# A change to a kernel

A Trainium2 kernel in raw Bass. Each change is traced through the code before it is run; then its result is given, and at the end why.

## The inputs

From the reference program:

~~~python
kernel_name = 'mk_adaln_d1_jaxref_r8_11a09c'
~~~

The reference program's inputs, by name, type and shape:

~~~text
L0_attn_x: float32 [8, 1024, 128]
L0_attn_mask: int32 [4, 256]
L0_attn_Wq: float32 [128, 128]
L0_attn_bq: float32 [128]
L0_attn_Wk: float32 [128, 128]
L0_attn_bk: float32 [128]
L0_attn_Wv: float32 [128, 128]
L0_attn_bv: float32 [128]
L0_attn_Wo: float32 [128, 128]
L0_attn_bo: float32 [128]
L0_ffn_gate_w: float32 [8, 128]
L0_ffn_lb_bias: float32 [8]
L0_ffn_expert_gate_w: float32 [8, 64, 128]
L0_ffn_expert_up_w: float32 [8, 64, 128]
L0_ffn_expert_down_w: float32 [8, 128, 64]
L0_ffn_shared_gate_w: float32 [128, 128]
L0_ffn_shared_up_w: float32 [128, 128]
L0_ffn_shared_down_w: float32 [128, 128]
L0_c: float32 [8, 128]
L0_wmod: float32 [128, 768]
~~~

## The kernel

This version passes the check below. Parts that the changes do not touch are left out, as marked.

~~~python
from contextlib import ExitStack
import concourse.bass as bass
from concourse import mybir
F32 = mybir.dt.float32
BF16 = mybir.dt.bfloat16
ALU = mybir.AluOpType
ACT = mybir.ActivationFunctionType
AX_X = mybir.AxisListType.X
ts = bass.ts
P = 128
CPB = 8
HEADS, HD = 16, 8
HV = HD + 1
FV = HEADS * HV
# ... lines 15 to 18 left out
LN_EPS = 1e-5
def at(b, c, lag):
    while lag > c:
        b, c = b - 1, c + CPB
    return b, c - lag, b * CPB + (c - lag)
def adaln_block(nc, x_in, wq, bq, wk, bk, wv, bv, wo, bo, gate_w, lb_bias, eg_w, eu_w, ed_w,
                sg_w, su_w, sd_w, cond, wmod, out):
    B, S, D = x_in.shape
    E, I, _ = eg_w.shape
    NCH = B * S // P
# ... lines 29 to 31 left out
    with ExitStack() as ctx:
        def sb(name, shape, dt=F32):
            return ctx.enter_context(nc.sbuf_tensor(name, shape, dt))
        def bank(name):
            return ctx.enter_context(nc.psum_tensor(name, [P, 512], F32))
        def sem(name):
            return ctx.enter_context(nc.semaphore(name))
        x_all = sb("x_all", [P, XCH * P])
        h2T_all = sb("h2T_all", [P, NCH * P])
        w_qkv = sb("w_qkv", [P, 3 * P])
        w_o = sb("w_o", [P, P])
        w_o_ga = sb("w_o_ga", [P, P])
# ... lines 44 to 56 stand in the diff
        raw_d = sb("raw_d", [P, UNITS * P])
        raw_r = sb("raw_r", [E, D])
        gwT = sb("gwT", [P, UNITS, P])
        uwT = sb("uwT", [P, UNITS, P])
        dwT = sb("dwT", [P, UNITS, P])
        rwT = sb("rwT", [P, E])
        ident = sb("ident", [P, P])
        ident_b = sb("ident_b", [P, P], BF16)
        tri = sb("tri", [P, P])
        head_mask = sb("head_mask", [P, FV])
        pick = sb("pick", [E, UNITS - 1, 2, I], BF16)
        ones_b = sb("ones_b", [P, P], BF16)
        ones_f = sb("ones_f", [P, P])
# ... lines 70 to 87 stand in the diff
        xn2 = sb("xn2", [P, 2, P])
        hT = sb("hT", [P, 2, P])
        h2T_w = sb("h2T_w", [P, CPB, P])
        e_qk = sb("e_qk", [P, 2, 2 * P])
        qk = sb("qk", [P, 4, 2 * P])
# ... lines 93 to 98 stand in the diff
        nd = sb("nd", [P, FV])
        den = sb("den", [P, HEADS])
        rec = sb("rec", [P, HEADS])
        val = sb("val", [P, 2, P])
        valT = sb("valT", [P, 2, P])
        logits = sb("logits", [P, NCH * E])
        gl = [sb(f"gl{i}", [P, NCH * E]) for i in range(6)]
        gm = sb("gm", [P, 6, NCH])
        sel_m1 = sb("sel_m1", [P, NCH * E], BF16)
        sel_w = sb("sel_w", [P, CPB * E], BF16)
# ... lines 109 to 114 left out
        ps_t = bank("ps_t")
        ps_a = bank("ps_a")
        ps_q = bank("ps_q")
        ps_i = bank("ps_i")
        ps_s = bank("ps_s")
        ps_c = [bank(f"ps_c{k}") for k in range(3)]
        ps_g = [ps_t, ps_a]
        ps_u = [ps_q, ps_i]
        ps_o = [ps_s, ps_c[0]]
        x_loaded = [sem(f"x_loaded{b}") for b in range(B)]
# ... lines 125 to 154 stand in the diff
        def pair_cols(b, c):
            if isinstance(b, int):
                step_no = b * CPB + c
                return (0 if step_no + 2 < NCH else 2), (4 if step_no >= 6 else 2)
            return 0, 4
        def stat_before(pair):
            if isinstance(pair, int):
                return sum(2 if p < 4 or p > NCH // 2 else 4 for p in range(pair))
            return 4 * pair - 8
        def valid(n):
            return not isinstance(n, int) or 0 <= n < NCH
        def wait_count(eng, name, value, cap=None):
            if isinstance(value, int):
                if cap is not None:
                    value = min(value, cap)
                if value <= 0:
                    return
            eng.wait_ge(s[name], value)
        @block.sync
        def _(sp):
            def load(dst, src, done):
                sp.dma_start(dst, src).then_inc(done, 16)
            x_rows = x_in.rearrange("b (c p) d -> b p c d", p=P)
            out_rows = out.rearrange("b (t c p) d -> b t p c d", p=P, c=4)
            def x_batch(b):
                return x_all[:, ts(b, CPB * P)].rearrange("p (c d) -> p c d", d=D)
            load(x_batch(0), x_rows[0], x_loaded[0])
            load(cond_sb[:], cond, w_loaded)
            load(wmod_sb[:], wmod, w_loaded)
            for k, (w, b_) in enumerate(((wq, bq), (wk, bk), (wv, bv))):
# ... lines 185 to 191 stand in the diff
                load(raw[:, 0:UNITS - 1, :], we.rearrange("e i d -> (e i) d").rearrange("(u p) d -> p u d", p=P),
                     w2_loaded)
                load(raw[:, UNITS - 1, :], ws, w2_loaded)
            load(raw_d[:, 0:E * I].rearrange("h (e i) -> h e i", e=E), ed_w.rearrange("e h i -> h e i"), w2_loaded)
# ... lines 196 to 201 stand in the diff
                sp.dma_start(h2T_all[:, bass.ds(b * (CPB * P) + half * 512, 512)],
                             h2T_w[:, 4 * half:4 * half + 4, :]).then_inc(h2T_stored[half], 16)
            with sp.Fori(0, B) as b:
                for half in range(2):
                    store_h2T(b, half)
            with sp.Fori(0, B) as b:
                for t in range(2):
                    sp.wait_ge(s["fin_done"], 2 * b + t + 1)
                    sp.dma_start(out_rows[bass.ds(b, 1), t][0],
                                 x_all[:, bass.ds(b * (CPB * P) + t * 512, 512)]
                                 .rearrange("p (c d) -> p c d", d=D)).then_inc(out_stored, 16)
            for half in range(2):
                sp.wait_ge(h2T_stored[half], 16 * B)
            sp.wait_ge(out_stored, 16 * TILES)
        @block.gpsimd
        def _(pool):
            n = [0]
            def made(ins, wait=True):
                ins.then_inc(s["const_ident"], 1)
                n[0] += 1
                if wait:
                    pool.wait_ge(s["const_ident"], n[0])
            made(nc.gpsimd.memset(ident[:], 0.0))
            made(nc.gpsimd.affine_select(out=ident[:], in_=ident[:], compare_op=ALU.not_equal, fill=1.0,
                                         base=0, pattern=[[-1, P]], channel_multiplier=1))
            made(nc.gpsimd.tensor_copy(ident_b[:], ident[:]))
            made(nc.gpsimd.memset(tri[:], 1.0))
            made(nc.gpsimd.affine_select(out=tri[:], in_=tri[:], compare_op=ALU.is_ge, fill=0.0,
                                         base=0, pattern=[[1, P]], channel_multiplier=-1))
            hm = head_mask[:].rearrange("p (h m) -> p h m", m=HV)
            made(nc.gpsimd.memset(head_mask[:], 1.0))
            made(nc.gpsimd.affine_select(out=hm, in_=hm, compare_op=ALU.is_ge, fill=0.0,
                                         base=0, pattern=[[-HD, HEADS], [0, HV]], channel_multiplier=1))
            made(nc.gpsimd.affine_select(out=hm, in_=hm, compare_op=ALU.is_ge, fill=0.0,
                                         base=HD - 1, pattern=[[HD, HEADS], [0, HV]], channel_multiplier=-1))
            made(nc.gpsimd.memset(pick[:], -MASKED_OUT))
            made(nc.gpsimd.affine_select(out=pick[:], in_=pick[:], compare_op=ALU.is_equal, fill=0.0,
                                         base=0, pattern=[[2, UNITS - 1], [1, 2], [0, I]], channel_multiplier=-1))
            made(nc.gpsimd.iota(order[:], pattern=[[-1, E]], base=E, channel_multiplier=0,
# ... lines 241 to 246 stand in the diff
                    pool.wait_ge(s["elu_done"], n2 + 1)
                    pool.wait_ge(s["v_done"], n2 + 1)
                    if not isinstance(n2, int) or n2 >= 2:
                        pool.wait_ge(s["C_done"], 3 * n2 - 3)
                    k_b = qk[:, c2 % 4, P:2 * P].rearrange("p (h d o) -> p h d o", h=HEADS, o=1)
                    v_b = v_aug[:, c2 % 4].rearrange("p h (o m) -> p h o m", o=1)
                    shape = [P, HEADS, HD, HV]
# ... lines 254 to 259 stand in the diff
                for c in range(CPB):
                    step(b, c)
            for c in range(CPB):
                step(B, c)
        @block.tensor
        def _(pe):
            mm = nc.tensor.matmul
            pe.wait_ge(w_loaded, 160)
# ... lines 268 to 289 stand in the diff
                    if valid(n):
                        if k == 0:
                            pe.wait_ge(s["kv_done"], n + 1)
                        wait_count(pe, "qm_done", 3 * n - 2 + k)
                        h0, h1 = THIRDS[k]
                        w = HD * HV
                        mm(ps_c[k][:, 0:(h1 - h0) * w], tri[:], kv[:, c3 % 2, h0 * w:h1 * w],
# ... lines 297 to 299 left out
                if valid(m):
                    pe.wait_ge(s["valT_done"], m + 1)
                    pe.wait_ge(s["woga_done"], b5 + 1)
                    wait_count(pe, "elu_done", m + 4, NCH)
                    wait_count(pe, "v_done", m + 4, NCH)
                    if not valid(m + 3):
                        pe.wait_ge(s["x1_done"], m)
                    mm(ps_a[:, 0:P], ones_b[:], gabo_parts[:, ts(b5, D)], start=True, stop=False)
                    mm(ps_a[:, 0:P], valT[:, c5 % 2, :], w_o_ga[:], start=False, stop=True).then_inc(s["y_done"], 1)
                prefix(1)
                _, c0, a = at(b, c, 0)
                if valid(a):
                    pe.wait_ge(s["xn_done"], a + 1)
                    wait_count(pe, "hT_done", a)
                    wait_count(pe, "h2T_done", a - 7)
                    wait_count(pe, "logits_done", a - 8)
                    nc.tensor.transpose(ps_t[:, 0:P], xn[:, c0 % 2, :], ident[:]).then_inc(s["xnT_done"], 1)
# ... lines 317 to 323 stand in the diff
                        pe.wait_ge(s["qT_done"], n + 1)
                        pe.wait_ge(s["sbd_done"], 7 * b3 + c3)
                        wait_count(pe, "add_done", 7 * b3 + c3 - 1)
                        mm(ps_i[:, 0:FV], qT[:, c3 % 2, :], s_bd[:, (c3 - 1) % 2, :],
                           start=True, stop=True).then_inc(s["inter_done"], 1)
                _, c2, q = at(b, c, 2)
                if valid(q):
                    pe.wait_ge(s["elu_done"], q + 1)
                    wait_count(pe, "valT_done", q - 2)
                    wait_count(pe, "qT_done", q)
                    nc.tensor.transpose(ps_q[:, 0:P], qk[:, c2 % 4, 0:P], ident[:]).then_inc(s["qT_ps"], 1)
                _, c1, r = at(b, c, 1)
                if valid(r):
                    pe.wait_ge(s["hT_done"], r + 1)
                    wait_count(pe, "x1_done", r - 3)
# ... lines 339 to 344 left out
                if valid(v):
                    pe.wait_ge(s["norm_done"], v + 1)
                    wait_count(pe, "qT_done", v + 3, NCH)
                    if not valid(v + 2):
                        pe.wait_ge(s["valT_done"], v)
                    nc.tensor.transpose(ps_q[:, 0:P], val[:, c4 % 2, :], ident[:]).then_inc(s["valT_ps"], 1)
                _, c8, l = at(b, c, 8)
                _, c7, u = at(b, c, 7)
                if valid(l):
                    pe.wait_ge(s["h2T_done"], l + 1)
                    wait_count(pe, "hT_done", l + 9, NCH)
                    wait_count(pe, "logits_done", l)
                    mm(ps_t[:, 256:256 + E], h2T_w[:, c8, :], rwT[:], start=True, stop=True)\
                        .then_inc(s["logits_ps"], 1)
                if valid(u):
                    pe.wait_ge(s["xn2_done"], u + 1)
# ... lines 361 to 367 stand in the diff
                    step(b, c)
            for c in range(CPB):
                step(B, c)
            pe.wait_ge(s["qm_done"], 3 * NCH)
            pe.wait_ge(s["x1_done"], NCH)
            pe.wait_ge(s["add_done"], 7 * B)
            pe.wait_ge(s["sbd_done"], 7 * B)
            pe.wait_ge(w2_loaded, 128)
            for bank_, shared, raw in ((ps_c[0], 0, raw_g), (ps_c[1], 1, raw_u), (ps_c[2], 2, raw_d)):
                for u in range(UNITS):
                    src = raw[:, u, :] if raw is not raw_d else raw_d[:, ts(u, P)]
# ... lines 379 to 384 stand in the diff
                pe.wait_ge(s["selw_done"], b + 1)
                if not first:
                    pe.wait_ge(s["selT_done"], b)
                sel_ps = ps_q[:].bitcast(BF16)
# ... lines 389 to 394 stand in the diff
            pe.wait_ge(s["selT_done"], B)
            pe.wait_ge(s["gate_dve"], 25)
            pe.wait_ge(s["gate_act"], 5)
            def gate_up(b, i):
# ... lines 399 to 401 left out
                h2 = h2T_all[:, bass.ds(b * (CPB * P) + t * 512, 512)]
# ... lines 403 to 410 left out
                mm(ps_u[i % 2][:], uwT[:, u, :], h2, start=True, stop=True).then_inc(s["u_done"], 1)
            def down(b, i):
# ... lines 413 to 417 left out
                for j in range(4):
                    last = mm(ps_o[t][:, ts(j, P)], hid[:, i % 2, ts(j, P)], dwT[:, u, :],
                              start=(u == 0 and j == 0), stop=(u == UNITS - 1), skip_group_check=True)
                last.then_inc(s["down_done"], 1)
# ... lines 422 to 431 left out
                expert_row(b, False)
            expert_row(B - 1, True)
        @block.scalar
        def _(act):
# ... lines 436 to 457 stand in the diff
                    a_b, a_c, a = b + 1, 0, (b + 1) * CPB
                if isinstance(a, int) and a >= NCH:
                    return
                pair = b * 4 + c // 2
                act.wait_ge(s["ln_done"], pair + 1)
                wait_count(act, "xnT_done", a - 1)
                par, col = (c // 2) % 2, c % 2
                A(xn[:, a_c % 2, :], x_all[:, ts(a, P)], ACT.Identity, bias=nmr[:, par, col:col + 1],
                  scale=rstd[:, par, col:col + 1]).then_inc(s["xn_done"], 1)
            def step(b, c):
                _, c0, a = at(b, c, 0)
                if valid(a):
# ... lines 470 to 475 left out
                    A(hT[:, c0 % 2, :], ps_t[:, 0:P], ACT.Identity, bias=mod1[:, 0:1],
                      scale=mod1[:, 1:2]).then_inc(s["hT_done"], 1)
                _, c7, u = at(b, c, 7)
                if valid(u):
                    j = c7 % 2
                    pair = b * 4 + (c - 1) // 2 + 1 if c else b * 4
                    act.wait_ge(s["ln_done"], pair + 1)
                    wait_count(act, "xn2T_ps", u - 1)
                    par = pair_par(c)
                    A(xn2[:, j, :], x_all[:, ts(u, P)], ACT.Identity, bias=nmr[:, par, 2 + j:3 + j],
                      scale=rstd[:, par, 2 + j:3 + j]).then_inc(s["xn2_done"], 1)
                _, c2, q = at(b, c, 2)
                b2 = b - 1 if c < 2 else b
                if valid(q):
                    act.wait_ge(s["qT_ps"], q + 1)
                    bq_, cq_, _ = at(b, c, 4)
                    wait_count(act, "inter_done", 7 * bq_ + cq_)
                    A(qT[:, c2 % 2, :], ps_q[:, 0:P], ACT.Copy).then_inc(s["qT_done"], 1)
                _, c1, r = at(b, c, 1)
                if valid(r):
                    act.wait_ge(s["qkv_done"], r + 1)
                    bk_, ck_, old = at(b, c, 5)
                    wait_count(act, "ktv_done", 7 * bk_ + min(ck_ + 1, 7))
                    wait_count(act, "kv_done", r - 3)
                    A(v_aug[:, c1 % 4, :, 0:HD], ps_a[:, 2 * P:3 * P].rearrange("p (h m) -> p h m", m=HD),
# ... lines 501 to 506 stand in the diff
                    wait_count(act, "y_done", v - 1)
                    A(valT[:, c4 % 2, :], ps_q[:, 0:P], ACT.Copy).then_inc(s["valT_done"], 1)
                _, c8, l = at(b, c, 8)
                if valid(l):
                    act.wait_ge(s["logits_ps"], l + 1)
                    if valid(u):
                        act.wait_ge(s["xn2T_ps"], u + 1)
                    A(logits[:, ts(l, E)], ps_t[:, 256:256 + E], ACT.Copy).then_inc(s["logits_done"], 1)
                if valid(u):
                    b7, _, _ = at(b, c, 7)
                    if c7 == 0:
                        A(mod2[:], modT[:, 3:5, bass.ds(b7, 1)].rearrange("p k o -> p (k o)"), ACT.Copy)\
                            .then_inc(s["mod2_done"], 1)
                        act.wait_ge(s["mod2_done"], b7 + 1)
                    act.wait_ge(s["xn2T_ps"], u + 1)
                    if not isinstance(b7, int) or b7 > 0:
# ... lines 523 to 535 stand in the diff
                    step(b, c)
            for c in range(CPB):
                step(B, c)
            act.wait_ge(s["gate_pe"], 1)
            A(gwT[:, 0:4, :].rearrange("p u d -> p (u d)"), ps_c[0][:], ACT.Copy).then_inc(s["gate_act"], 1)
            A(uwT[:, 0:4, :].rearrange("p u d -> p (u d)"), ps_c[1][:], ACT.Copy).then_inc(s["gate_act"], 1)
            A(dwT[:, 4, :], ps_i[:, 256:384], ACT.Copy)
            A(gwT[:, 4, :], ps_i[:, 0:128], ACT.Copy)
            A(uwT[:, 4, :], ps_i[:, 128:256], ACT.Copy).then_inc(s["gate_act"], 1)
# ... lines 545 to 550 stand in the diff
            with act.Fori(0, B) as b:
                choice(b)
            def expert_row(b):
                for i in range(10):
# ... lines 555 to 558 left out
                    A(silu_g[:, i % 2, :], ps_g[i % 2][:], ACT.Silu).then_inc(s["silu_done"], 1)
# ... lines 560 to 563 left out
        def _(dve):
            V = nc.vector
            V.memset(neg1[:], -1.0)
            V.memset(ones_b[:], 1.0)
# ... lines 568 to 637 stand in the diff
                b3, c3, n = at(b, c, 3)
                if valid(n):
                    q = qk[:, c3 % 4, 0:P]
                    wait_count(dve, "red_done", n)
                    for k, (h0, h1) in enumerate(THIRDS):
                        dve.wait_ge(s["C_done"], 3 * n + k + 1)
                        rows = (h1 - h0) * HD
                        V.tensor_tensor(prod[:, h0 * HD * HV:h1 * HD * HV].rearrange("p (r m) -> p r m", m=HV),
                                        ps_c[k][:, 0:rows * HV].rearrange("p (r m) -> p r m", m=HV),
                                        q[:, h0 * HD:h1 * HD].rearrange("p (r o) -> p r o", o=1)
                                        .broadcast_to([P, rows, HV]), ALU.mult).then_inc(s["qm_done"], 1)
                b5, c5, m = at(b, c, 5)
                if valid(m):
                    dve.wait_ge(s["y_done"], m + 1)
                    V.tensor_tensor(x_all[:, ts(m, P)], ps_a[:, 0:P], x_all[:, ts(m, P)], ALU.add)\
                        .then_inc(s["x1_done"], 1)
                    if c5 == CPB - 1 and (is_reg or b < B):
                        V.tensor_tensor(w_o_ga[:], w_o[:], ga_bc[:, ts(b, D)], ALU.mult).then_inc(s["woga_done"], 1)
                pairs = c % 2 == 0 and (is_reg or no <= NCH + 4)
                if pairs:
                    lo, hi = pair_cols(b, c)
                    if hi == 4:
                        dve.wait_ge(s["x1_done"], no - 4)
# ... lines 661 to 673 stand in the diff
                    bo_, co_, old = at(b, c, 5)
                    wait_count(dve, "kv_done", r - 3)
                    wait_count(dve, "ktv_done", 7 * bo_ + min(co_ + 1, 7))
                    wait_count(dve, "qT_ps", r - 3)
                    V.scalar_tensor_tensor(out=qk[:, c1 % 4, :], in0=e_qk[:, c1 % 2, :], scalar=1.0,
                                           in1=ps_a[:, 0:2 * P], op0=ALU.min, op1=ALU.max).then_inc(s["elu_done"], 1)
                if valid(n):
                    src = red
                    dve.wait_ge(s["red_done"], n + 1)
                    if c3 > 0:
# ... lines 684 to 693 stand in the diff
                    V.tensor_scalar(den[:], num[:, :, HD], 1e-6, None, ALU.add).then_inc(s["den_done"], 1)
                    dve.wait_ge(s["den_done"], n + 1)
                    V.reciprocal(rec[:], den[:]).then_inc(s["rec_done"], 1)
                    dve.wait_ge(s["rec_done"], n + 1)
                    wait_count(dve, "valT_ps", n - 1)
# ... lines 699 to 713 stand in the diff
            for b in range(2, B):
                dve.wait_ge(x_loaded[b], 16)
            with dve.Fori(1, B) as b:
                for c in range(CPB):
                    step(b, c)
            for c in range(CPB):
                step(B, c)
            n = [0]
            def link(ins):
                ins.then_inc(s["gate_dve"], 1)
                n[0] += 1
                dve.wait_ge(s["gate_dve"], n[0])
# ... lines 726 to 729 left out
            row = [P, NCH, E]
            order_b = order[:].rearrange("p (o e) -> p o e", o=1).broadcast_to(row)
            dve.wait_ge(s["logits_done"], NCH)
            link(V.tensor_tensor(by_chunk(gl[0][:]), by_chunk(logits[:]),
                                 lb_bc[:].rearrange("p (o e) -> p o e", o=1).broadcast_to(row), ALU.add))
            dve.wait_ge(s["gate_act"], 4)
# ... lines 736 to 759 left out
            def choice(b):
                wait_count(dve, "selT_ps", b)
                V.tensor_copy(sel_w[:], sel_m1[:, ts(b, CPB * E)]).then_inc(s["selw_done"], 1)
            choice(0)
            dve.wait_ge(s["gate_pe"], 2)
            link(V.tensor_scalar(wmean[:, 0, :], ps_a[:, E:2 * E], 1.0, None, ALU.max))
            link(V.reciprocal(wmean[:, 1, :], wmean[:, 0, :]))
            link(V.tensor_tensor(wmean[:, 2, :], ps_a[:, 0:E], wmean[:, 1, :], ALU.mult))
            dve.wait_ge(s["gate_act"], 5)
            for u in range(UNITS - 1):
                for a in range(2):
                    rows = slice(a * I, (a + 1) * I)
                    last = V.tensor_scalar(dwT[rows, u, :], dwT[rows, u, :], wmean[rows, 2, 2 * u + a:2 * u + a + 1],
                                           None, ALU.mult)
# ... lines 774 to 779 stand in the diff
                V.tensor_tensor(ffn[:].rearrange("p (j d) -> p j d", d=D),
                                ps_o[t][:].rearrange("p (j d) -> p j d", d=D),
                                gb_bc[:, ts(b, D)].rearrange("p (o d) -> p o d", o=1).broadcast_to([P, 4, D]),
                                ALU.mult).then_inc(s["ffn_done"], 1)
                dve.wait_ge(s["ffn_done"], tile + 1)
                xs = x_all[:, bass.ds(b * (CPB * P) + t * 512, 512)]
                V.tensor_tensor(xs, xs, ffn[:], ALU.add).then_inc(s["fin_done"], 1)
# ... lines 787 to 825 left out
~~~

## The check

Each version is built for the chip and then run in the instruction-level simulator with its race detector on. The run must end, and the outputs must be finite and agree with the reference within bounds. A version can fail by a data race, a semaphore race, a deadlock, NaN or inf, wrong values, a read of memory that it has not written, or a refusal by the build. The simulator fills memory that was never written with NaN and refuses most reads of bytes that still belong to an earlier tile.

## Change 1, to the kernel above

~~~diff
--- before.py
+++ after.py
@@ -44,13 +44,15 @@
         wmod_sb = sb("wmod_sb", [P, 6 * D])
         cond_sb = sb("cond_sb", [B, D])
         condT = sb("condT", [P, 3, B])
-        condT_b = sb("condT_b", [P, B, P])
+        spread = sb("spread", [B, B, P])
         modT = sb("modT", [P, 6, B])
         mod1 = sb("mod1", [P, 2])
         mod2 = sb("mod2", [P, 2])
         ga_bc = sb("ga_bc", [P, B * D])
         gb_bc = sb("gb_bc", [P, B * D])
-        sgn_bc = sb("sgn_bc", [P, B * D])
+        g_raw = sb("g_raw", [B, 2 * D])
+        g_sgn = sb("g_sgn", [B, 2 * D])
+        g8 = sb("g8", [B, 2 * D])
         lb_bc = sb("lb_bc", [P, E])
         raw_g = sb("raw_g", [P, UNITS, D])
         raw_u = sb("raw_u", [P, UNITS, D])
@@ -70,18 +72,17 @@
         neg1 = sb("neg1", [P, 1])
         order = sb("order", [P, E])
         bias_row = sb("bias_row", [1, 3 * P])
-        bo_row = sb("bo_row", [1, P])
-        rest = sb("rest", [1, B * D])
+        bo_8 = sb("bo_8", [B, P])
+        rest = sb("rest", [B, 3 * P])
         bias_parts = sb("bias_parts", [P, 3 * P], BF16)
-        gabo_row = sb("gabo_row", [1, B * D])
+        gabo = sb("gabo", [B, D])
+        gabo_p = sb("gabo_p", [B, 3, D], BF16)
         gabo_parts = sb("gabo_parts", [P, B * D], BF16)
         st = sb("st", [P, 4, 6])
-        agg = sb("agg", [P, 4, 2])
+        agg = sb("agg", [P, 2, 4, 2])
+        half_m = sb("half_m", [P, 4])
         ve = sb("ve", [P, 4])
-        lnv = sb("lnv", [P, 4])
-        y0 = sb("y0", [P, 4])
-        nt1 = sb("nt1", [P, 4])
-        nt2 = sb("nt2", [P, 4])
+        neg_mean = sb("neg_mean", [P, 4])
         rstd = sb("rstd", [P, 2, 4])
         nmr = sb("nmr", [P, 2, 4])
         xn = sb("xn", [P, 2, P])
@@ -93,6 +94,7 @@
         v_aug = sb("v_aug", [P, 4, HEADS, HV])
         kv = sb("kv", [P, 2, KVW])
         qT = sb("qT", [P, 2, P])
+        s_full = sb("s_full", [P, FV])
         s_bd = sb("s_bd", [P, 2, FV])
         prod = sb("prod", [P, KVW])
         red = sb("red", [P, FV])
@@ -125,30 +127,31 @@
         w_loaded = sem("w_loaded")
         w2_loaded = sem("w2_loaded")
         out_stored = sem("out_stored")
-        names = """const_ident const_all dve_const setup_pe setup_act setup_dve
+        names = """const_ident const_all dve_const gabo_split setup_pe setup_act setup_dve
             xn_done xnT_done hT_done qkv_done v_done exp_done elu_done kv_done C_done qm_done red_done
-            qT_ps qT_done ktv_done sbd_done inter_done add_done den_done rec_done norm_done
-            valT_ps valT_done y_done x1_done woga_done stat_done agg_done ve_done rs_act newton ln_done
+            qT_ps qT_done ktv_done s_read sbd_done inter_done add_done den_done rec_done norm_done
+            valT_ps valT_done y_done x1_done woga_done stat_done agg_done ve_done rstd_done ln_done
             mod1_done mod2_done xn2_done xn2T_ps h2T_done logits_ps logits_done
-            gate_dve gate_act gate_pe selw_done selT_ps selT_done
+            gb_ps gb_done gate_dve gate_act gate_pe selw_done selT_ps selT_done
             g_done u_done silu_done hid_done down_done ffn_done fin_done""".split()
         s = {n: sem(n) for n in names}
+        gabo_moved = sem("gabo_moved")
         h2T_stored = [sem("h2T_stored0"), sem("h2T_stored1")]
-        def split_row(dve, parts, row, n, done, base):
+        def split_row(dve, part, row, rows, n, done, base):
             for k in range(3):
                 src = row if k == 0 else rest
-                nc.vector.tensor_copy(parts[32 * k:32 * k + 1, 0:n], src[0:1, 0:n]).then_inc(done, 1)
+                nc.vector.tensor_copy(part(k), src[0:rows, 0:n]).then_inc(done, 1)
                 dve.wait_ge(done, base + 2 * k + 1)
                 if k < 2:
-                    nc.vector.tensor_copy(hop[0:1, 0:n], parts[32 * k:32 * k + 1, 0:n]).then_inc(done, 1)
+                    nc.vector.tensor_copy(hop[0:rows, 0:n], part(k)).then_inc(done, 1)
                     dve.wait_ge(done, base + 2 * k + 2)
-                    nc.vector.tensor_tensor(rest[0:1, 0:n], src[0:1, 0:n], hop[0:1, 0:n],
+                    nc.vector.tensor_tensor(rest[0:rows, 0:n], src[0:rows, 0:n], hop[0:rows, 0:n],
                                             ALU.subtract).then_inc(s["rest_done"], 1)
                     rest_count[0] += 1
                     dve.wait_ge(s["rest_done"], rest_count[0])
         s["rest_done"] = sem("rest_done")
         rest_count = [0]
-        hop = sb("hop", [1, B * D])
+        hop = sb("hop", [B, 3 * P])
         block = ctx.enter_context(nc.Block())
         def pair_par(c):
             return ((c - 1) // 2 + 1) % 2 if c else 0
@@ -185,7 +188,7 @@
                 load(w_qkv[:, ts(k, P)], w, w_loaded)
                 load(bias_row[0:1, ts(k, P)], b_.rearrange("(a n) -> a n", a=1), w_loaded)
             load(w_o[:], wo, w_loaded)
-            load(bo_row[0:1, :], bo.rearrange("(a n) -> a n", a=1), w_loaded)
+            load(bo_8[:], bo.rearrange("(a n) -> a n", a=1).to_broadcast([B, P]), w_loaded)
             load(raw_r[:], gate_w, w2_loaded)
             load(lb_bc[:], lb_bias.rearrange("(a n) -> a n", a=1).to_broadcast([P, E]), w2_loaded)
             for raw, we, ws in ((raw_g, eg_w, sg_w), (raw_u, eu_w, su_w)):
@@ -196,6 +199,11 @@
             load(raw_d[:, E * I:], sd_w, w2_loaded)
             for b in range(1, B):
                 load(x_batch(b), x_rows[b], x_loaded[b])
+            sp.wait_ge(s["gabo_split"], 5)
+            sp.wait_ge(s["dve_const"], 2)
+            for k in range(3):
+                load(gabo_parts[32 * k:32 * k + 1, :].rearrange("o (b d) -> o b d", d=D), gabo_p[:, k, :],
+                     gabo_moved)
             def store_h2T(b, half):
                 _, _, last = at(b, 4 * half + 3, 0)
                 sp.wait_ge(s["h2T_done"], last + 1)
@@ -241,6 +249,21 @@
                                 allow_small_or_imprecise_dtypes=True))
             made(nc.gpsimd.memset(x_all[:, NCH * P:], 0.0))
             nc.gpsimd.memset(ones_f[:], 1.0).then_inc(s["const_all"], 1)
+            def norm_factors(pair, par, lo, hi):
+                if isinstance(pair, int) and pair == 0:
+                    pool.wait_ge(s["dve_const"], 2)
+                pool.wait_ge(s["agg_done"], stat_before(pair) + hi - lo)
+                nc.gpsimd.tensor_scalar(neg_mean[:, lo:hi], agg[:, par, lo:hi, 0], -1.0, None, ALU.mult)
+                nc.gpsimd.tensor_scalar(ve[:, lo:hi], agg[:, par, lo:hi, 1], LN_EPS, None, ALU.add)\
+                    .then_inc(s["ve_done"], 1)
+                pool.wait_ge(s["ve_done"], pair + 1)
+                wait_count(pool, "xn_done", 2 * pair - 2, NCH)
+                wait_count(pool, "xn2_done", 2 * pair - 10)
+                nc.gpsimd.tensor_tensor(rstd[:, par, lo:hi], ve[:, lo:hi], half_m[:, lo:hi], ALU.pow)\
+                    .then_inc(s["rstd_done"], 1)
+                pool.wait_ge(s["rstd_done"], pair + 1)
+                nc.gpsimd.tensor_tensor(nmr[:, par, lo:hi], neg_mean[:, lo:hi], rstd[:, par, lo:hi], ALU.mult)\
+                    .then_inc(s["ln_done"], 1)
             def step(b, c):
                 _, c2, n2 = at(b, c, 2)
                 if not isinstance(n2, int) or 0 <= n2 < NCH:
@@ -254,6 +277,16 @@
                     nc.gpsimd.tensor_tensor(kv[:, c2 % 2, :].rearrange("p (h d m) -> p h d m", h=HEADS, d=HD),
                                             k_b.broadcast_to(shape), v_b.broadcast_to(shape),
                                             ALU.mult).then_inc(s["kv_done"], 1)
+                b3, c3, n = at(b, c, 3)
+                if valid(n) and c3 < CPB - 1:
+                    pool.wait_ge(s["s_read"], 7 * b3 + c3 + 1)
+                    wait_count(pool, "inter_done", 7 * b3 + c3 - 1)
+                    nc.gpsimd.tensor_tensor(s_bd[:, c3 % 2, :], s_full[:], head_mask[:], ALU.mult)\
+                        .then_inc(s["sbd_done"], 1)
+                if c % 2 == 0 and (not isinstance(b, int) or b * CPB + c <= NCH + 4):
+                    lo, hi = pair_cols(b, c)
+                    norm_factors(b * 4 + c // 2 + 1, (c // 2 + 1) % 2, lo, hi)
+            norm_factors(0, 0, 0, 2)
             for c in range(CPB):
                 step(0, c)
             with pool.Fori(1, B) as b:
@@ -268,22 +301,22 @@
             pe.wait_ge(s["const_ident"], 2)
             nc.tensor.transpose(ps_t[:, 0:B], cond_sb[:], ident[0:B, 0:B]).then_inc(s["setup_pe"], 1)
             pe.wait_ge(s["setup_dve"], 3)
-            for k in range(6):
+            for k in (0, 1, 3, 4):
                 last = mm(ps_a[:, k * B:(k + 1) * B], wmod_sb[:, ts(k, D)], condT[:, 2, :], start=True, stop=True)
             last.then_inc(s["setup_pe"], 1)
-            pe.wait_ge(s["setup_dve"], 4)
-            for half in range(2):
-                for k, banks in ((2, (ps_q, ps_i)), (5, (ps_s, ps_c[0]))):
-                    for b in range(4):
-                        last = mm(banks[half][:, ts(b, D)], condT_b[:, 4 * half + b, :], wmod_sb[:, ts(k, D)],
-                                  start=True, stop=True)
+            for i, k in enumerate((2, 5)):
+                last = mm(ps_q[0:B, ts(i, D)], condT[:, 2, :], wmod_sb[:, ts(k, D)], start=True, stop=True)
             last.then_inc(s["setup_pe"], 1)
-            pe.wait_ge(w2_loaded, 128)
-            nc.tensor.transpose(ps_c[1][:, 0:E], raw_r[:], ident[0:E, 0:E]).then_inc(s["setup_pe"], 1)
-            pe.wait_ge(s["setup_act"], 4)
+            pe.wait_ge(s["setup_act"], 3)
             pe.wait_ge(s["const_all"], 1)
             pe.wait_ge(s["dve_const"], 1)
-            pe.wait_ge(s["setup_dve"], 11)
+            pe.wait_ge(s["setup_dve"], 10)
+            def spread_g(k, banks, ready):
+                for half in range(2):
+                    for b in range(4):
+                        last = mm(banks[half][:, ts(b, D)], spread[:, 4 * half + b, :], g8[:, ts(k, D)],
+                                  start=True, stop=True)
+                last.then_inc(ready, 1)
             def step(b, c):
                 b3, c3, n = at(b, c, 3)
                 def prefix(k):
@@ -317,7 +350,7 @@
                 prefix(2)
                 if valid(n):
                     if c3 < CPB - 1:
-                        wait_count(pe, "sbd_done", 7 * b3 + c3)
+                        wait_count(pe, "s_read", 7 * b3 + c3)
                         mm(ps_s[:, 0:FV], qk[:, c3 % 4, P:2 * P], v_aug[:, c3 % 4].rearrange("p h m -> p (h m)"),
                            start=(c3 == 0), stop=True, skip_group_check=True).then_inc(s["ktv_done"], 1)
                     if c3 > 0:
@@ -361,7 +394,17 @@
                     wait_count(pe, "hT_done", u + 8, NCH)
                     wait_count(pe, "h2T_done", u)
                     nc.tensor.transpose(ps_t[:, 128:256], xn2[:, c7 % 2, :], ident[:]).then_inc(s["xn2T_ps"], 1)
-            for c in range(CPB):
+            step(0, 0)
+            pe.wait_ge(s["setup_dve"], 14)
+            spread_g(0, (ps_i, ps_s), s["setup_pe"])
+            pe.wait_ge(w2_loaded, 128)
+            nc.tensor.transpose(ps_c[0][:, 0:E], raw_r[:], ident[0:E, 0:E]).then_inc(s["setup_pe"], 1)
+            step(0, 1)
+            step(0, 2)
+            pe.wait_ge(s["setup_act"], 4)
+            for c in range(3, CPB):
+                if c == 5:
+                    pe.wait_ge(gabo_moved, 48)
                 step(0, c)
             with pe.Fori(1, B) as b:
                 for c in range(CPB):
@@ -379,6 +422,7 @@
                     dst = bank_[:, ts(u, P)] if u < 4 else ps_i[:, ts(shared, P)]
                     last = nc.tensor.transpose(dst, src, ident[:])
             last.then_inc(s["gate_pe"], 1)
+            spread_g(1, (ps_s, ps_q), s["gb_ps"])
             pe.wait_ge(s["gate_dve"], 21)
             mm(ps_a[:, 0:2 * E], ones_f[:], tot[:], start=True, stop=True).then_inc(s["gate_pe"], 1)
             def choice(b, first):
@@ -389,6 +433,7 @@
                 for j in range(CPB):
                     last = nc.tensor.transpose(sel_ps[0:E, ts(j, P)], sel_w[:, ts(j, E)], ident_b[:])
                 last.then_inc(s["selT_ps"], 1)
+            pe.wait_ge(s["gb_done"], 1)
             choice(0, True)
             with pe.Fori(1, B) as b:
                 choice(b, False)
@@ -436,22 +481,14 @@
             A = nc.scalar.activation
             act.wait_ge(s["setup_pe"], 1)
             act.wait_ge(s["dve_const"], 1)
-            A(lnv[:, 0:1], neg1[:], ACT.Ln, scale=-1.0).then_inc(s["setup_act"], 1)
             A(condT[:, 0, :], ps_t[:, 0:B], ACT.Exp, scale=-1.0).then_inc(s["setup_act"], 1)
             act.wait_ge(s["setup_pe"], 2)
-            A(modT[:].rearrange("p k b -> p (k b)"), ps_a[:, 0:6 * B], ACT.Copy).then_inc(s["setup_act"], 1)
-            act.wait_ge(s["setup_pe"], 4)
-            A(rwT[:], ps_c[1][:, 0:E], ACT.Copy)
-            A(ga_bc[:, 0:512], ps_q[:], ACT.Copy)
-            A(ga_bc[:, 512:1024], ps_i[:], ACT.Copy)
-            A(gb_bc[:, 0:512], ps_s[:], ACT.Copy)
-            A(gb_bc[:, 512:1024], ps_c[0][:], ACT.Copy).then_inc(s["setup_act"], 1)
-            act.wait_ge(s["setup_dve"], 5)
-            def norm_act(n_pair, lo, hi):
-                act.wait_ge(s["ve_done"], n_pair + 1)
-                A(lnv[:, lo:hi], ve[:, lo:hi], ACT.Ln).then_inc(s["rs_act"], 1)
-                act.wait_ge(s["rs_act"], 2 * n_pair + 1)
-                A(y0[:, lo:hi], lnv[:, lo:hi], ACT.Exp, scale=-0.5).then_inc(s["rs_act"], 1)
+            A(modT[:, 0:2, :].rearrange("p k b -> p (k b)"), ps_a[:, 0:2 * B], ACT.Copy)
+            A(modT[:, 3:5, :].rearrange("p k b -> p (k b)"), ps_a[:, 3 * B:5 * B], ACT.Copy)\
+                .then_inc(s["setup_act"], 1)
+            act.wait_ge(s["setup_pe"], 3)
+            A(g_raw[:], ps_q[0:B, 0:2 * D], ACT.Copy).then_inc(s["setup_act"], 1)
+            act.wait_ge(s["setup_dve"], 4)
             def xn1(b, c):
                 a_b, a_c, a = b, c, b * CPB + c
                 if c == CPB:
@@ -501,6 +538,11 @@
                       ACT.Copy).then_inc(s["v_done"], 1)
                     wait_count(act, "elu_done", r - 1)
                     A(e_qk[:, c1 % 2, :], ps_a[:, 0:2 * P], ACT.Exp, bias=neg1[:]).then_inc(s["exp_done"], 1)
+                b3, c3, n = at(b, c, 3)
+                if valid(n) and c3 < CPB - 1:
+                    act.wait_ge(s["ktv_done"], 7 * b3 + c3 + 1)
+                    wait_count(act, "sbd_done", 7 * b3 + c3)
+                    A(s_full[:], ps_s[:, 0:FV], ACT.Copy).then_inc(s["s_read"], 1)
                 _, c4, v = at(b, c, 4)
                 if valid(v):
                     act.wait_ge(s["valT_ps"], v + 1)
@@ -523,13 +565,14 @@
                         act.wait_ge(h2T_stored[c7 // 4], b7 * 16)
                     A(h2T_w[:, c7, :], ps_t[:, 128:256], ACT.Identity, bias=mod2[:, 0:1],
                       scale=mod2[:, 1:2]).then_inc(s["h2T_done"], 1)
-                if c % 2 == 0 and (not isinstance(b, int) or b * CPB + c <= NCH + 4):
-                    lo, hi = pair_cols(b, c)
-                    norm_act(b * 4 + c // 2 + 1, lo, hi)
                 xn1(b, c + 1)
-            norm_act(0, 0, 2)
             xn1(0, 0)
-            for c in range(CPB):
+            step(0, 0)
+            act.wait_ge(s["setup_pe"], 5)
+            A(ga_bc[:, 0:512], ps_i[:], ACT.Copy)
+            A(ga_bc[:, 512:1024], ps_s[:], ACT.Copy)
+            A(rwT[:], ps_c[0][:, 0:E], ACT.Copy).then_inc(s["setup_act"], 1)
+            for c in range(1, CPB):
                 step(0, c)
             with act.Fori(1, B) as b:
                 for c in range(CPB):
@@ -545,6 +588,9 @@
             act.wait_ge(s["gate_dve"], 1)
             A(gl[1][:], gl[0][:], ACT.Exp, scale=-1.0).then_inc(s["gate_act"], 1)
             A(dwT[:, 0:4, :].rearrange("p u d -> p (u d)"), ps_c[2][:], ACT.Copy).then_inc(s["gate_act"], 1)
+            act.wait_ge(s["gb_ps"], 1)
+            A(gb_bc[:, 0:512], ps_s[:], ACT.Copy)
+            A(gb_bc[:, 512:1024], ps_q[:], ACT.Copy).then_inc(s["gb_done"], 1)
             def choice(b):
                 act.wait_ge(s["selT_ps"], b + 1)
                 A(selT[:, ts(b, CPB * P)], ps_q[0:E, :].bitcast(BF16), ACT.Copy).then_inc(s["selT_done"], 1)
@@ -568,70 +614,13 @@
             V.memset(v_aug[:], 1.0)
             V.memset(bias_parts[:], 0.0)
             V.memset(gabo_parts[:], 0.0).then_inc(s["dve_const"], 1)
-            dve.wait_ge(s["setup_act"], 2)
-            V.tensor_scalar(condT[:, 0, :], condT[:, 0, :], 1.0, None, ALU.add).then_inc(s["setup_dve"], 1)
-            dve.wait_ge(s["setup_dve"], 1)
-            V.reciprocal(condT[:, 1, :], condT[:, 0, :]).then_inc(s["setup_dve"], 1)
-            dve.wait_ge(s["setup_dve"], 2)
-            V.tensor_tensor(condT[:, 2, :], ps_t[:, 0:B], condT[:, 1, :], ALU.mult).then_inc(s["setup_dve"], 1)
-            dve.wait_ge(s["setup_dve"], 3)
-            V.tensor_copy(condT_b[:], condT[:, 2, :].rearrange("p (b o) -> p b o", o=1).broadcast_to([P, B, P]))\
-                .then_inc(s["setup_dve"], 1)
-            dve.wait_ge(s["setup_act"], 3)
-            V.tensor_scalar(modT[:, 1, :], modT[:, 1, :], 1.0, None, ALU.add)
-            V.tensor_scalar(modT[:, 4, :], modT[:, 4, :], 1.0, None, ALU.add)\
-                .then_inc(s["setup_dve"], 1)
-            V.tensor_scalar(bias_row[0:1, 0:2 * P], bias_row[0:1, 0:2 * P], 1.0, None, ALU.add)\
-                .then_inc(s["setup_dve"], 1)
-            dve.wait_ge(s["setup_dve"], 6)
-            split_row(dve, bias_parts, bias_row, 3 * P, s["setup_dve"], 6)
-            dve.wait_ge(s["setup_act"], 4)
-            k = 11
-            for g in (ga_bc, gb_bc):
-                V.tensor_scalar(sgn_bc[:], g[:], 0.0, 2.0, ALU.is_ge, ALU.mult).then_inc(s["setup_dve"], 1)
-                k += 1
-                dve.wait_ge(s["setup_dve"], k)
-                V.tensor_scalar(sgn_bc[:], sgn_bc[:], -1.0, None, ALU.add).then_inc(s["setup_dve"], 1)
-                k += 1
-                dve.wait_ge(s["setup_dve"], k)
-                V.tensor_tensor(g[:], g[:], sgn_bc[:], ALU.mult).then_inc(s["setup_dve"], 1)
-                k += 1
-                dve.wait_ge(s["setup_dve"], k)
-                V.scalar_tensor_tensor(out=g[:], in0=g[:], scalar=0.25, in1=sgn_bc[:], op0=ALU.max, op1=ALU.mult)\
-                    .then_inc(s["setup_dve"], 1)
-                k += 1
-                dve.wait_ge(s["setup_dve"], k)
-            V.tensor_tensor(gabo_row[0:1, :].rearrange("p (b d) -> p b d", d=D),
-                            ga_bc[0:1, :].rearrange("p (b d) -> p b d", d=D),
-                            bo_row[0:1, :].rearrange("p (b d) -> p b d", b=1).broadcast_to([1, B, D]),
-                            ALU.mult).then_inc(s["setup_dve"], 1)
-            k += 1
-            dve.wait_ge(s["setup_dve"], k)
-            split_row(dve, gabo_parts, gabo_row, B * D, s["setup_dve"], k)
-            V.tensor_tensor(w_o_ga[:], w_o[:], ga_bc[:, 0:D], ALU.mult).then_inc(s["woga_done"], 1)
+            V.memset(half_m[:], -0.5).then_inc(s["dve_const"], 1)
             def statistics(lo, hi, chunks):
                 for col in range(lo, hi):
                     V.bn_stats(st[:, col, :], x_all[:, ts(chunks[col], P)]).then_inc(s["stat_done"], 1)
-            def mean_var(lo, hi, before):
+            def mean_var(par, lo, hi):
                 for col in range(lo, hi):
-                    V.bn_aggr(agg[:, col, :], st[:, col, :]).then_inc(s["agg_done"], 1)
-                dve.wait_ge(s["agg_done"], before + hi - lo)
-                V.tensor_scalar(ve[:, lo:hi], agg[:, lo:hi, 1], LN_EPS, None, ALU.add).then_inc(s["ve_done"], 1)
-            def newton(pair, par, lo, hi):
-                dve.wait_ge(s["rs_act"], 2 * pair + 2)
-                V.tensor_tensor(nt1[:, lo:hi], y0[:, lo:hi], y0[:, lo:hi], ALU.mult).then_inc(s["newton"], 1)
-                dve.wait_ge(s["newton"], 4 * pair + 1)
-                V.tensor_tensor(nt2[:, lo:hi], nt1[:, lo:hi], ve[:, lo:hi], ALU.mult).then_inc(s["newton"], 1)
-                dve.wait_ge(s["newton"], 4 * pair + 2)
-                V.tensor_scalar(nt1[:, lo:hi], nt2[:, lo:hi], -0.5, 1.5, ALU.mult, ALU.add).then_inc(s["newton"], 1)
-                dve.wait_ge(s["newton"], 4 * pair + 3)
-                wait_count(dve, "xn_done", 2 * pair - 2, NCH)
-                wait_count(dve, "xn2_done", 2 * pair - 10)
-                V.tensor_tensor(rstd[:, par, lo:hi], y0[:, lo:hi], nt1[:, lo:hi], ALU.mult).then_inc(s["newton"], 1)
-                dve.wait_ge(s["newton"], 4 * pair + 4)
-                V.scalar_tensor_tensor(out=nmr[:, par, lo:hi], in0=agg[:, lo:hi, 0], scalar=-1.0,
-                                       in1=rstd[:, par, lo:hi], op0=ALU.mult, op1=ALU.mult)\
-                    .then_inc(s["ln_done"], 1)
+                    V.bn_aggr(agg[:, par, col, :], st[:, col, :]).then_inc(s["agg_done"], 1)
             def step(b, c):
                 is_reg = not isinstance(b, int)
                 no = b * CPB + c
@@ -661,13 +650,16 @@
                     pair = b * 4 + c // 2 + 1
                     statistics(lo, hi, [no + 2, no + 3, no - 6, no - 5])
                     dve.wait_ge(s["stat_done"], stat_before(pair) + hi - lo)
+                    wait_count(dve, "ln_done", pair - 1)
+                    if not valid(n):
+                        mean_var((c // 2 + 1) % 2, lo, hi)
                 if valid(n):
                     dve.wait_ge(s["qm_done"], 3 * n + 3)
                     V.tensor_reduce(red[:].rearrange("p (h m) -> p h m", m=HV),
                                     prod[:].rearrange("p (h d m) -> p h m d", d=HD, m=HV), AX_X, ALU.add)\
                         .then_inc(s["red_done"], 1)
-                if pairs:
-                    mean_var(lo, hi, stat_before(pair))
+                    if pairs:
+                        mean_var((c // 2 + 1) % 2, lo, hi)
                 _, c1, r = at(b, c, 1)
                 if valid(r):
                     dve.wait_ge(s["exp_done"], r + 1)
@@ -684,10 +676,6 @@
                         dve.wait_ge(s["inter_done"], 7 * b3 + c3)
                         V.tensor_tensor(nd[:], ps_i[:, 0:FV], red[:], ALU.add).then_inc(s["add_done"], 1)
                         src = nd
-                    if c3 < CPB - 1:
-                        dve.wait_ge(s["ktv_done"], 7 * b3 + c3 + 1)
-                        V.tensor_tensor(s_bd[:, c3 % 2, :], ps_s[:, 0:FV], head_mask[:], ALU.mult)\
-                            .then_inc(s["sbd_done"], 1)
                     if c3 > 0:
                         dve.wait_ge(s["add_done"], 7 * b3 + c3)
                     num = src[:].rearrange("p (h m) -> p h m", m=HV)
@@ -699,15 +687,42 @@
                     V.tensor_tensor(val[:, c3 % 2, :].rearrange("p (h m) -> p h m", m=HD), num[:, :, 0:HD],
                                     rec[:].rearrange("p (h o) -> p h o", o=1).broadcast_to([P, HEADS, HD]),
                                     ALU.mult).then_inc(s["norm_done"], 1)
-                if pairs:
-                    newton(pair, (c // 2 + 1) % 2, lo, hi)
             dve.wait_ge(x_loaded[0], 16)
-            dve.wait_ge(s["const_all"], 1)
             statistics(0, 2, [0, 1])
             dve.wait_ge(s["stat_done"], 2)
-            mean_var(0, 2, 0)
-            newton(0, 0, 0, 2)
+            mean_var(0, 0, 2)
+            dve.wait_ge(s["setup_act"], 1)
+            V.tensor_scalar(condT[:, 0, :], condT[:, 0, :], 1.0, None, ALU.add).then_inc(s["setup_dve"], 1)
+            dve.wait_ge(s["setup_dve"], 1)
+            V.reciprocal(condT[:, 1, :], condT[:, 0, :]).then_inc(s["setup_dve"], 1)
+            dve.wait_ge(s["setup_dve"], 2)
+            V.tensor_tensor(condT[:, 2, :], ps_t[:, 0:B], condT[:, 1, :], ALU.mult).then_inc(s["setup_dve"], 1)
+            dve.wait_ge(s["setup_act"], 2)
+            V.tensor_scalar(modT[:, 1, :], modT[:, 1, :], 1.0, None, ALU.add)
+            V.tensor_scalar(modT[:, 4, :], modT[:, 4, :], 1.0, None, ALU.add)\
+                .then_inc(s["setup_dve"], 1)
+            V.tensor_scalar(bias_row[0:1, 0:2 * P], bias_row[0:1, 0:2 * P], 1.0, None, ALU.add)\
+                .then_inc(s["setup_dve"], 1)
+            dve.wait_ge(s["setup_dve"], 5)
+            split_row(dve, lambda k: bias_parts[32 * k:32 * k + 1, 0:3 * P], bias_row, 1, 3 * P, s["setup_dve"], 5)
+            dve.wait_ge(s["setup_act"], 3)
+            V.tensor_scalar(g_sgn[:], g_raw[:], 0.0, 2.0, ALU.is_ge, ALU.mult).then_inc(s["setup_dve"], 1)
+            dve.wait_ge(s["setup_dve"], 11)
+            V.tensor_scalar(g_sgn[:], g_sgn[:], -1.0, None, ALU.add).then_inc(s["setup_dve"], 1)
+            dve.wait_ge(s["setup_dve"], 12)
+            V.tensor_tensor(g_raw[:], g_raw[:], g_sgn[:], ALU.mult).then_inc(s["setup_dve"], 1)
+            dve.wait_ge(s["setup_dve"], 13)
+            V.scalar_tensor_tensor(out=g8[:], in0=g_raw[:], scalar=0.25, in1=g_sgn[:], op0=ALU.max, op1=ALU.mult)\
+                .then_inc(s["setup_dve"], 1)
+            dve.wait_ge(s["setup_dve"], 14)
+            V.tensor_tensor(gabo[:], g8[:, 0:D], bo_8[:], ALU.mult).then_inc(s["setup_dve"], 1)
+            dve.wait_ge(s["setup_dve"], 15)
+            split_row(dve, lambda k: gabo_p[:, k, :], gabo, B, D, s["gabo_split"], 0)
+            dve.wait_ge(s["const_all"], 1)
             for c in range(CPB):
+                if c == 3:
+                    dve.wait_ge(s["setup_act"], 4)
+                    V.tensor_tensor(w_o_ga[:], w_o[:], ga_bc[:, 0:D], ALU.mult).then_inc(s["woga_done"], 1)
                 if c == 6:
                     dve.wait_ge(x_loaded[1], 16)
                 step(0, c)
@@ -774,6 +789,7 @@
             link(last)
             with dve.Fori(1, B) as b:
                 choice(b)
+            dve.wait_ge(s["gb_done"], 1)
             def finish(tile, b, t):
                 dve.wait_ge(s["down_done"], UNITS * (tile + 1))
                 wait_count(dve, "fin_done", tile)
~~~

### Trace

**Step 1. The diff, hunk by hunk.**
- Buffers: `condT_b`, `sgn_bc`, `bo_row`, `gabo_row`, `lnv`, `y0`, `nt1`, `nt2` go. `spread`, `g_raw`, `g_sgn`, `g8`, `bo_8`, `gabo`, `gabo_p`, `half_m`, `neg_mean`, `s_full` come; `agg` gains a parity axis.
- Semaphores: `gabo_split`, `s_read`, `rstd_done`, `gb_ps`, `gb_done`, `gabo_moved` are new; `rs_act` and `newton` go. `split_row` takes a part function and a row count.
- sync: `bo_8` is a broadcast load; three DMAs move `gabo_p` into `gabo_parts`.
- gpsimd: `norm_factors` computes rstd by pow; the `s_bd` mask multiply moves here.
- tensor: gates come out as 8 rows in `ps_q`; `spread_g` broadcasts them through `spread` into (`ps_i`, `ps_s`), later (`ps_s`, `ps_q`).
- scalar: `g_raw` copy, `s_full` copy, `ga_bc` after step(0,0), `gb_bc` in the tail.
- vector: setup moves after `mean_var(0, 0, 2)`; Newton is removed; `w_o_ga` is built at c == 3; `gb_done` is waited on before `finish`.

With `out` as x, B is 8, CPB 8 and NCH 64 from the constants (`ga_bc[:, 512:1024]` fits B*D = 1024).

**Step 2. Setup counters.** `setup_pe`: cond transpose 1, mod columns 2, gate rows 3, `spread_g(0)` 4, router transpose 5. `setup_act`: Exp 1, `modT` 2, `g_raw` 3, `rwT` 4. `setup_dve`: 1, 2, 3, `modT` 4, `bias_row` 5, split five more = 10, sign chain 11 to 14, `gabo` 15. The waits include PE 3, 10 and 14, ACT 4, and DVE 5 and 15; each matches. The old 11 fell to 10 because the `condT_b` increment left.

**Step 3. Does setup deadlock?** PE runs step(0, 0), then waits `setup_dve` 14. DVE gets there from `setup_act` 3, which needs `setup_pe` 3, issued before step(0, 0). PE's step(0, 0) needs `xn_done` 1, which needs `ln_done` 1 from Pool, which needs `agg_done` 2 (DVE's first work) and `dve_const` 2. ACT waits `setup_pe` 5 after its step(0, 0), and PE issues that after its own step(0, 0) and the loads. No cycle appears.

**Step 4. New names: who writes each before its first read?**
- `g_raw`: `A(g_raw[:], ps_q[0:B, 0:2 * D], ACT.Copy)`, before `setup_act` 3.
- `g_sgn`, `g8`: the DVE chain, ending at 14.
- `bo_8`: the sync load; PE's 160 wait on `w_loaded` precedes everything that leads to DVE's chain.
- `gabo`, `gabo_p`: DVE, 15 and `gabo_split` 5.
- `half_m`: memset on `dve_const` 2, which Pool waits for at pair 0.
- `neg_mean`, `s_full`: Pool, and ACT under `s_read`.
- `spread`: allocated as `spread = sb("spread", [B, B, P])` and read as the stationary operand in `mm(banks[half][:, ts(b, D)], spread[:, 4 * half + b, :], g8[:, ts(k, D)], ...)`. Which line writes it?

**Step 5. Search for a writer of `spread`.** Pool's constants are `ident`, `ident_b`, `tri`, `head_mask`, `pick`, `order`, the `x_all` tail and `ones_f`. None touches `spread`. The hunk at old 241 adds only `norm_factors`. DVE's memsets are `neg1`, `ones_b`, `v_aug`, `bias_parts`, `gabo_parts` and `half_m`, plus unseen unchanged lines. No sync load targets it. Could a changed line sit between hunks? Offsets: hunk 1 +2, hunk 2 −1, hunk 3 +1, hunk 4 +1, the 185 hunk 0, the 196 hunk +5, total +8; the next header is -241 +249, so no hunk that changes the line count is missing up to the constant section. Omitted lines are identical in the old version, which had no name `spread`. A writer therefore does not exist.

**Step 6. Consequence.** At `spread_g(0, (ps_i, ps_s), s["setup_pe"])`, PE reads partitions 0..7 of `spread`, 8·128 fp32 each, never written. The buffer is meant to hold one-hot rows; it holds NaN fill. Even if the read were let through, `ga_bc` would be NaN, then `w_o_ga`, then x. This happens on every schedule, after step(0, 0).

**Step 7. LayerNorm on Pool.** Pair p uses `agg` parity p % 2. DVE waits `ln_done` ≥ p−1, so pairs up to p−2, the last readers of that parity, are finished. `stat_before(1)` = 2, and the wait is 2 + 2 = 4 `agg_done`; in step(0, 0) `mean_var` runs through `if not valid(n)`. For even c with valid n it runs after `red`. Both branches cover each pair once. `rstd` for pair p waits `xn_done` 2p−2, the reads of pair p−2. `ve` is rewritten only after the pow of the earlier pair, waited for by `rstd_done`.

**Step 8. State path.** ACT writes `s_full` after `sbd_done` ≥ 7b3+c3, so Pool's last read is over. Pool overwrites `s_bd[:, c3 % 2]` after `inter_done` ≥ 7b3+c3−1. At c3 = 2 the slot's reader is inter of c3 = 1, count 7b3+1: met exactly. At c3 = 0 the reader is inter of c = 7 before, count 7b3, while the wait asks 7b3−1. Is that open? Pool also waits `s_read`, which follows `ktv_done` of this chunk; that matmul is issued after the earlier inter, and the Trainium skill (TensorE: Matmul & The Clock Gate) states that MATMULs start and complete in program order. This closes it. PE's rewrite of `ps_s` waits `s_read` 7b3+c3, ACT's earlier read.

**Step 9. Banks in the tail.** `spread_g(1)` writes `ps_s` and `ps_q` after `sbd_done` 7B and `x1_done` NCH, which imply the last reads of both. `choice(0, True)` and later work follow `gb_done` 1. At the start, `ps_i` and `ps_s` are refilled for ga; inter and ktv first write at c ≥ 3, after `setup_act` 4. `ps_c[0]` holds the router transpose until the same wait.

**Step 10. `gabo_parts`.** SP waits for five splits and both memsets; PE waits `gabo_moved` 48 = 3·16 before c == 5, its first use. The rows are 0, 32 and 64, and the remaining rows are zero from the memset. Whether the builder takes `ALU.pow` on gpsimd is something the Trainium skill does not say; no printed line shows a refusal.

**Step 11. Weighing.** Counters, slots and banks hold. The one certain fault is `spread`, read by eight matmuls without any writer. It precedes every value derived from the gates. The forecast is a failure as a read of never-written memory, with NaN as the nearest other label.

Verdict before the run: it reads memory that it has not written, or goes out of bounds (chance of passing: 3 in 100).

### Result

The version read memory that it had not written, or went out of bounds.

~~~text
RuntimeError: Attempt to read data for sbuf tensor spread (id: 14) accessed memory that's uninitialized
~~~

## Trying a fix

Steps 4 to 6 found this. The message's sbuf tensor `spread` (id 14) is the stationary operand of `spread_g`, and no line writes it. The repair must supply one-hot rows on Pool before `const_all`, which PE already awaits; placed last, they shift no earlier `const_ident` count.

~~~diff
--- before.py
+++ after.py
@@ -249,4 +249,7 @@
                                 allow_small_or_imprecise_dtypes=True))
             made(nc.gpsimd.memset(x_all[:, NCH * P:], 0.0))
+            made(nc.gpsimd.memset(spread[:], 0.0))
+            made(nc.gpsimd.affine_select(out=spread[:], in_=spread[:], compare_op=ALU.not_equal, fill=1.0,
+                                         base=0, pattern=[[-1, B], [0, P]], channel_multiplier=1))
             nc.gpsimd.memset(ones_f[:], 1.0).then_inc(s["const_all"], 1)
             def norm_factors(pair, par, lo, hi):
~~~

Row k of `spread` becomes 1.0 only at block k, so each product copies row b of `g8` to all 128 partitions. Pool waits for both writes before the increment of `const_all`, and PE waits for that. No buffer or semaphore is added. The remaining risk is a fault that the first one hid, in the pow on Pool, the gate values or the state path; that weighs moderately. Chance of passing: 85 in 100.

The patched version failed with a data race.

~~~text
RaceCondition: Single-core race (core 0)
WRITE(neg_mean) without proper synchronization with prior op READ(neg_mean) which is Pool instruction #24, but this WRITE is only synchronized with Pool instructions through #23.
Prior Instruction I-194 :  PL TensorTensor wait:S[rstd_done]>=1 out=[dt.float32@nmr_set:[[8, 128], [1, 2]]] in=[dt.float32@neg_mean_set:[[4, 128], [1, 2]], dt.float32@rstd_set:[[8, 128], [1, 2]]] op=AluOpType.mult  update:S[ln_done]++1
Current Instruction I-196 :  PL TensorScalarPtr wait:S[agg_done]>=4 out=[dt.float32@neg_mean_set:[[4, 128], [1, 2]]] in=[dt.float32@agg_set+8:[[16, 128], [2, 2]], -1] op0=AluOpType.mult reverse0=False op1=AluOpType.bypass reverse1=False apply_transpose=False is_tensor_scalar_addr=False is_scalar_tensor_tensor=False is_tensor_tensor_scan=False negate_second_output=False 
~~~

### A second try, on top of the first

The run shows that the first fault is gone and that one it hid now shows. `rstd_done` 1 covers Pool instruction #23, the pow of pair 0. The `nmr` product, #24, reads `neg_mean` and raises `ln_done`, but pair 1 rewrites `neg_mean` behind only `agg_done` 4; DVE's second `mean_var` asks `ln_done` 0, so it carries no proof of #24. The change's move to a single `neg_mean` buffer set this off. Pool must wait for `ln_done` to reach `pair` first. The same slip stands at `st`: the change dropped DVE's wait on `agg_done`, so step(0, 2) rewrites columns that step(0, 0)'s `bn_aggr` reads, with no covering wait between. Before `statistics`, DVE needs `agg_done` at `stat_before(pair)`, the count of all earlier aggregations.

~~~diff
--- before.py
+++ after.py
@@ -257,4 +257,5 @@
                     pool.wait_ge(s["dve_const"], 2)
                 pool.wait_ge(s["agg_done"], stat_before(pair) + hi - lo)
+                wait_count(pool, "ln_done", pair)
                 nc.gpsimd.tensor_scalar(neg_mean[:, lo:hi], agg[:, par, lo:hi, 0], -1.0, None, ALU.mult)
                 nc.gpsimd.tensor_scalar(ve[:, lo:hi], agg[:, par, lo:hi, 1], LN_EPS, None, ALU.add)\
@@ -652,4 +653,5 @@
                         dve.wait_ge(s["x1_done"], no - 4)
                     pair = b * 4 + c // 2 + 1
+                    wait_count(dve, "agg_done", stat_before(pair))
                     statistics(lo, hi, [no + 2, no + 3, no - 6, no - 5])
                     dve.wait_ge(s["stat_done"], stat_before(pair) + hi - lo)
~~~

Both waits name increments that the waiting engine has already issued: pairs 0 to pair - 1 on Pool and every earlier aggregation on DVE, with 4 * 4 - 8 = 8 at the first loop pair. Neither can deadlock, and no value changes. The main risk is a further hidden fault, in the state path through `s_full`, in the gate banks of the tail, or in a left-out line that leaned on a removed wait. Chance of passing: 77 in 100.

The patched version passed the check.

The run confirms that both faults the check reported are gone; the patched version was not run on a chip. The patch cures: each wait orders a rewrite after the last read of a reused buffer, and nothing of the change is undone. In both places the read and the rewrite are on one engine, and no run shows whether a chip would go wrong there. The `st` wait was never tested alone, so its need is not proven by a run. Pool's `neg_mean` and `ve` work no longer overlaps the previous `nmr` product. The forecast's "8 at the first loop pair" is false: that pair is 5, and `4 * 5 - 8` is 12.

## Why change 1 failed

The check's own rule decides the first fault: memory must be written before it is read. Before the change, `condT_b` was the stationary operand of the gate matmuls, written by a DVE `tensor_copy` and ordered by `setup_dve` 4.

The second rule is that on Pool or DVE a buffer may be rewritten only after a wait or an explicit drain that covers its last read; program order on the same engine was not enough for the check. Before the change DVE read the mean straight from `agg`, so there was no `neg_mean` to reuse. The wait on `agg_done` in the old `mean_var` also held back the next rewrite of `st`.

A chip is harmed by the first fault too. A matmul computes `lhsT.T @ rhs`, so leftover SBUF bytes in `spread` would form `ga_bc` and `gb_bc`, and through `ga_bc` also `w_o_ga`.

The trace in hindsight. The forecast was right. Steps 4 to 6 decided it: each new name was matched to a writer, and the hunk offsets (2−1+1+1+0+5 = 8, matching -241 +249) showed that no hunk that changes the line count was left unprinted up to the constant section. Steps 1 to 6 hold. Step 11 is too loose in two places: `spread` is read by eight matmuls in each of the two `spread_g` calls, sixteen in all, and it does not precede every value derived from the gates, since `gabo` is computed from `g8` without it. Step 7 covers `ve` and `agg` but not the reuse of `neg_mean`, which the next run reported as a race, nor of `st` by `statistics`, which no run reported; "Counters, slots and banks hold" was wider than the checks made. Step 10's doubt over `ALU.pow` on gpsimd is settled for build and simulator, since the patched version keeps it.

To carry over. When a change replaces a computed buffer with a matmul against a new constant operand, find the line that fills that constant and the wait that orders it before the first matmul. Hunk offsets can show that no hunk that changes the line count is left unprinted, and unchanged lines cannot write a buffer whose name is new. For each scratch buffer that is reused, also find the wait that covers its last read before the next write, even when both are on one engine, and check that no removed wait was doing that work.
